# A change to a kernel

A Trainium2 kernel in raw Bass. Each change is traced through the code before it is run; then its result is given, and at the end why.

## The inputs

The reference program's inputs, by name, type and shape:

~~~text
L0_attn_x: float32 [4, 512, 128]
L0_attn_in_proj_w: float32 [512, 128]
L0_attn_in_proj_b: float32 [512]
L0_attn_conv_w: float32 [256, 1, 4]
L0_attn_conv_b: float32 [256]
L0_attn_dt_w: float32 [256, 256]
L0_attn_dt_b: float32 [256]
L0_attn_A_log: float32 [256, 16]
L0_attn_B_w: float32 [16, 256]
L0_attn_B_b: float32 [16]
L0_attn_C_w: float32 [16, 256]
L0_attn_C_b: float32 [16]
L0_attn_D: float32 [256]
L0_attn_out_w: float32 [128, 256]
L0_attn_out_b: float32 [128]
L0_ffn_gate_w: float32 [128, 8]
L0_ffn_gate_b: float32 [8]
L0_ffn_w1: float32 [8, 128, 512]
L0_ffn_b1: float32 [8, 512]
L0_ffn_w2: float32 [8, 512, 128]
L0_ffn_b2: float32 [8, 128]
L1_attn_w_qkv: float32 [128, 384]
L1_attn_w_proj: float32 [128, 128]
L1_attn_b_proj: float32 [128]
L1_attn_ln_gamma: float32 [128]
L1_attn_ln_beta: float32 [128]
L1_ffn_gate_w: float32 [8, 128]
L1_ffn_w1: float32 [8, 128, 704]
L1_ffn_w2: float32 [8, 704, 128]
L1_ffn_w3: float32 [8, 128, 704]
L2_attn_w_in: float32 [384, 128]
L2_attn_w_out: float32 [128, 128]
L2_attn_ln_gamma: float32 [128]
L2_attn_ln_beta: float32 [128]
L2_ffn_gate_w: float32 [128, 8]
L2_ffn_w1: float32 [8, 128, 64]
L2_ffn_b1: float32 [8, 64]
L2_ffn_w2: float32 [8, 64, 128]
L2_ffn_b2: float32 [8, 128]
L3_attn_qkv_w: float32 [384, 128]
L3_attn_qkv_b: float32 [384]
L3_attn_out_w: float32 [128, 128]
L3_attn_out_b: float32 [128]
L3_ffn_Wg: float32 [128, 16]
L3_ffn_W1: float32 [16, 128, 256]
L3_ffn_b1: float32 [16, 256]
L3_ffn_W2: float32 [16, 256, 128]
L3_ffn_b2: float32 [16, 128]
~~~

## The kernel

This version passes the check below. Parts that the changes do not touch are left out, as marked.

~~~python
from contextlib import ExitStack
import numpy as np
import concourse.bass as bass
from concourse import mybir
F32 = mybir.dt.float32
BF16 = mybir.dt.bfloat16
I32 = mybir.dt.int32
U32 = mybir.dt.uint32
ALU = mybir.AluOpType
ACT = mybir.ActivationFunctionType
AX = mybir.AxisListType
P = 128
NB = 4
T = 512
TB = T // P
NT = NB * TB
D = 128
INNER = 256
NST = 16
KC = 4
NH = 16
DH = D // NH
# ... lines 23 to 27 left out
E3, FF3 = 16, 256
CAP = 160
# ... lines 30 to 32 left out
VW = DH + 1
SLOPE_AT = 2 * ST * P + NT * P
QPARTS = (0, 0, 1, 1, 0, 2)
KPARTS = (0, 1, 0, 1, 2, 0)
NG = len(QPARTS)
# ... lines 38 to 115 left out
def constants():
# ... lines 117 to 130 left out
    after = (i[None, :] > i[:, None]).astype(f)
# ... lines 132 to 156 left out
    rope = blob([("cos", cos), ("sin", sin)])
# ... lines 158 to 160 left out
def score_units(kind):
    units_a, units_b, stages = [], [], []
    for g in range(QUADS):
        hs = range(4 * g, 4 * g + 4)
        if kind == "causal":
            for n, h in enumerate(hs):
                units_a.append([(h, 3, 0, 512), (h, 2, 512, 384), (h, 0, 896, 128)])
                units_b.append((len(stages), n, [(h, 0, 0, 512), (h, 1, 512, 384), (h, 3, 896, 128)]))
            stages.append((g, "x", len(units_b), 3))
            units_a.append([(h, 1, 256 * n, 256) for n, h in enumerate(by_parity(hs))])
# ... lines 171 to 187 stand in the diff
    out, waiting, u = [], [], 0
    while u < len(units) or waiting:
        if u < len(units):
            out.append(("b", u))
        u += 1
        for s, (g, _, end, parts) in enumerate(stages):
            if end == u:
                waiting += [(u + lag, ("pv", (s, k, k == parts - 1))) for k in range(parts)]
                if s + 1 == len(stages) or stages[s + 1][0] != g:
                    waiting.append((u + lag + 2, ("bc", g)))
        if waiting and (waiting[0][0] <= u or u > len(units)):
            out.append(waiting.pop(0)[1])
# ... lines 200 to 208 left out
class Links:
# ... lines 210 to 220 left out
    def add(self, ins):
        ins.then_inc(self.sem, 1)
        self.n += 1
        return ins
    def wait(self, n=None):
        self.eng.wait_ge(self.sem, self.base + (self.n if n is None else n))
    def link(self, ins):
        self.add(ins)
        self.wait()
KIND = {1: "causal", 2: "rope", 3: "alibi"}
# ... lines 231 to 267 left out
def program(nc, x_in, blobs, at, out, layers=(0, 1, 2, 3)):
    ctx = ExitStack()
    with ctx:
        def sb(name, shape, dt=F32):
            return ctx.enter_context(nc.sbuf_tensor(name, shape, dt))
# ... lines 273 to 275 left out
        wa = sb("weights_even", [P, max(wide["l0"], wide["l2"] + 2 * T, SLOPE_AT + NH * P // 2)])
# ... lines 277 to 283 left out
        scratch = sb("scratch", [P, 17408])
# ... lines 285 to 290 left out
        act_g = sb("gated", [P, T])
# ... lines 292 to 308 left out
        ps = ctx.enter_context(nc.psum_tensor("ps", [P, 8, 512], F32))
        PV, UP, YB, MI = 4, 5, 6, 7
# ... lines 311 to 316 left out
        rope = [wa[:, wide["l2"] + T * n:wide["l2"] + T * (n + 1)] for n in range(2)]
        slope = wa[:, SLOPE_AT:SLOPE_AT + NH * P // 2].bitcast(BF16)
        stack = [scratch[:, 2048 * n:2048 * (n + 1)].bitcast(BF16).rearrange("p (s t) -> p s t", t=T)
                 for n in range(4)]
        pt = [scratch[:, 8192 + 4096 * n:8192 + 4096 * (n + 1)].rearrange("p (i c) -> p i c", i=4) for n in range(2)]
        pty = scratch[:, 16384:17408].rearrange("p (i c) -> p i c", i=4)
        vf = [scratch[:, 8192 + 512 * n:8192 + 512 * (n + 1)] for n in range(4)]
        part = [scratch[:, 10240 + 768 * n:10240 + 768 * (n + 1)].bitcast(BF16).rearrange("p (k t) -> p k t", t=T)
                for n in range(4)]
        nm = scratch[0:16, 13312:13824].bitcast(BF16).rearrange("p (k t) -> p k t", t=T)
# ... lines 327 to 333 stand in the diff
        def take(n):
            nonlocal o
            o += n
            return scratch[:, o - n:o]
        l0 = {"xp": take(2 * (T + KC - 1)).rearrange("p (g t) -> p g t", g=2)}
        for n in ("xc", "xconv", "dt", "dtx", "zs", "y", "da0", "da1", "ub", "hs", "hc", "tmp"):
            l0[n] = take(2 * T).rearrange("p (g t) -> p g t", g=2)
        l0["bcf"] = take(T)
        l0["bcm"] = take(T // 2).bitcast(BF16)
        l0["bcs"] = take(T // 2).bitcast(BF16)
        l0["sel"] = take(2 * NST * P // 2).bitcast(BF16).rearrange("p (s m) -> p s m", m=P)
        assert o <= 17408, o
        parts_d = nc.dram_tensor("parts_scratch", [4, NH, NG, DH, T], BF16, kind="Internal").ap()
        max_d = nc.dram_tensor("max_scratch", [2, 2, NH // 2, T], BF16, kind="Internal").ap()
        slots_d = nc.dram_tensor("slots_scratch", [SLOTS + NT * P, D], F32, kind="Internal").ap()
        xe = wa[:, 0:SLOTS].rearrange("p (n d) -> p n d", d=P)
        xet = wa[:, SLOTS:2 * SLOTS]
        gs = wa[:, 2 * SLOTS:2 * SLOTS + NT * P].rearrange("p (n d) -> p n d", d=P)
        PART = 32
        ro = 0
        def route(*shape, rows_=P, dt=F32):
            nonlocal ro
            n = int(np.prod(shape)) * (2 if dt == BF16 else 4) // 4
            v = scratch[0:rows_, ro:ro + n]
            ro += n
            v = v if dt == F32 else v.bitcast(dt)
            return v if len(shape) == 1 else v.rearrange("p (a b) -> p a b", b=shape[1])
        r_parts = route(NT, 3 * PART)
        r_hot = route(NT, 3 * PART)
        r_partst = route(NT * P, rows_=3 * PART, dt=BF16)
        r_hott = route(NT * P, rows_=3 * PART, dt=BF16)
        r_lg, r_w, r_hot1 = route(NT, E3), route(NT, E3), route(NT, E3)
        r_b16 = route(2, NT * E3, dt=BF16)
        r_m8, r_fi = route(NT, 8), route(NT, 8)
        r_i8 = route(NT, 8, dt=U32)
        r_junk = route((NT + 1) * P, dt=BF16)
        r_v = route(9, NT)
        r_idx = route(NT, dt=I32)
# ... lines 372 to 389 left out
        before = {l: ("pre" if l == first else l - 1) for l in layers}
# ... lines 391 to 396 left out
        KA = {1: KROWS, 3: MROW}
# ... lines 398 to 448 left out
        def _(pe):
# ... lines 450 to 560 left out
            def pe_route():
# ... lines 562 to 564 left out
                for i in range(NT):
                    mm = pe.matmul(ps[:, YB, E3 * i:E3 * (i + 1)], xnt[:, P * i:P * (i + 1)], W(l, "gate_w"),
                                   start=(i == 0), stop=True, skip_group_check=True)
                mm.then_inc(q[l, "logits_ready"], 1)
                pe.wait_ge(q[l, "stack_built"], 1)
                for k, src in enumerate((r_parts, r_hot)):
                    for i in range(NT):
                        mm = pe.transpose(ps[0:3 * PART, 4 * k + i // 4, P * (i % 4):P * (i % 4 + 1)], src[:, i, :],
                                          eye)
                    mm.then_inc(q[l, "stack_turned"], 1)
                pe.wait_ge(q[l, "stack_parts"], 1)
                pe.wait_ge(q[l, "stack_hot"], 1)
                for i in range(NT):
                    if i >= 2:
                        pe.wait_ge(q[l, "ranked"], i - 1)
                    for c in range(TB):
                        mm = pe.matmul(ps[:, 4 * (i % 2) + c, :], r_hott[:, P * i:P * (i + 1)],
                                       r_partst[:, T * c:T * (c + 1)], start=True, stop=True)
# ... lines 583 to 612 left out
                pe.wait_ge(q[l, "expert_out"], E3)
# ... lines 614 to 621 left out
            def attention_layer(l):
                kind = KIND[l]
                ua, ub, st = units[l]
# ... lines 625 to 627 left out
                def queries_keys(b):
                    pe.wait_ge(q[l, "xb_ready"], start[l, "xb_ready"] + b + 1)
                    pe.wait_ge(q[l, "exp_done"], start[l, "exp_done"] + b * NUB[l] + 2)
# ... lines 631 to 641 left out
                def heads(b):
                    if l != layers[-1]:
                        pe.wait_ge(xnt_ready[l], b + 1)
                    def scores_a(u):
# ... lines 646 to 652 left out
                        for h, j, col, n in ua[u]:
                            p0, s = head(h)
                            bank, c0 = base + col // 512, col % 512
                            o_ = ps[:, bank, c0:c0 + n]
                            lhs = stack[0][p0:p0 + KA[l], s, P * j:P * (j + 1)]
# ... lines 658 to 679 left out
                    def scores_b(u):
# ... lines 681 to 683 left out
                                pe.wait_ge(q[l, "evac_done"], start[l, "evac_done"] + len(names) * (b + 1))
                            else:
                                pe.wait_ge(q[l, "max_in"], start[l, "max_in"] + 32 * (b + 1))
                                pe.wait_ge(q[l, "max_parts"], start[l, "max_parts"] + b + 1)
# ... lines 688 to 695 stand in the diff
                            bank, c0 = base + col // 512, col % 512
                            o_ = ps[:, bank, c0:c0 + n]
                            first_ = bank not in begun
# ... lines 699 to 706 stand in the diff
                            if l == 1:
                                pe.matmul(o_, ks, qs[:, P * c:T], start=first_, stop=True, skip_group_check=True)
                                mm = pe.matmul(o_[:, 0:P], eyeb, W("c16", "mask_b"), start=False, stop=True,
                                               skip_group_check=True)
                            elif l == 2:
                                mm = pe.matmul(o_, ks, qs, start=True, stop=True)
# ... lines 713 to 722 left out
                    def values(s, part):
                        g, what, end, parts = st[s]
                        first_ = part == 0 and (s == 0 or st[s - 1][0] != g)
                        if part == 0:
                            pe.wait_ge(q[l, "exp_done"], start[l, "exp_done"] + b * NUB[l] + end + 2)
# ... lines 728 to 730 left out
                                pe.wait_ge(q[l, "values_ready"], start[l, "values_ready"] + b + 1)
                        if what == "x":
                            regions = [(0, 0, 0, 512, pt[g % 2]), (1, 128, 512, 384, pt[g % 2]), (3, 384, 896, 128, pt[g % 2])]
# ... lines 734 to 744 stand in the diff
                        if part == parts - 1:
                            mm.then_inc(q[l, "pv_done"], 1)
                    def denominators(g):
# ... lines 748 to 794 left out
            pe.sem_inc(q[0, "pv_done"], 2)
# ... lines 796 to 810 left out
        def _(act):
            al = sem("scalar_own")
            own = Links(act, al)
            def take_xnt(l, b):
                act.wait_ge(xn_turned[l], b + 1)
                act.activation(xnt[:, span(b)], ps[:, MI, :], ACT.Copy).then_inc(xnt_ready[l], 1)
            def gate_exp(l, b):
                act.wait_ge(q[l, "gate_diff"], start[l, "gate_diff"] + b + 1)
                if l == 2:
                    act.activation(cw2[:, :, 0:9], cw[:, :, 0:9], ACT.Exp).then_inc(q[l, "gate_exp"], 1)
                else:
                    act.activation(gd[:, 1, :], gd[:, 0, :], ACT.Exp).then_inc(q[l, "gate_exp"], 1)
            def hidden(l, b, f):
                act.wait_ge(q[l, "up_ready"], start[l, "up_ready"] + b * NF[l] + f + 1)
                if l == 1:
                    act.activation(act_t[:, :], ps[:, UP, :], ACT.Tanh, scale=0.5).then_inc(q[l, "tanh_done"], 1)
# ... lines 827 to 831 left out
            def gate_tanh(l, b):
# ... lines 833 to 836 left out
                act.activation(act_t[:, :], gs[:, bass.ds(b * TB, TB), :] if l == 3 else facc[:, :, :], ACT.Tanh, scale=0.5).then_inc(q[l, "fgate_ready"], 1)
            def layer0():
                l = 0
                act.wait_ge(s_w[0], 32)
                act.activation(small[:, 16:48], W(l, "a_log"), ACT.Exp).then_inc(q[l, "a_exp"], 1)
                act.wait_ge(dn_set, 1)
                with act.Fori(0, NB) as b:
# ... lines 844 to 848 left out
                    for g in range(2):
                        act.wait_ge(q[l, "proj_ready"], start[l, "proj_ready"] + NPROJ[l] * b + g + 3)
                        act.activation(l0["zs"][:, g, :], ps[:, 2 + g, :], ACT.Identity,
                                       bias=small[:, 10 + g:11 + g], scale=0.5).then_inc(q[l, "zbias_ready"], 1)
# ... lines 853 to 876 left out
                    def decay(s):
                        for g in range(2):
                            act.wait_ge(q[l, "da_free"], 2 * NST * b + 2 * s + g + 1)
                            act.activation(l0[f"da{s % 2}"][:, g, :], l0["dt"][:, g, :], ACT.Exp,
                                           scale=small[:, 16 + NST * g + s:17 + NST * g + s])\
# ... lines 882 to 891 left out
                    own.close("act0")
            def act_route():
                l = 3
                act.wait_ge(q[l, "logits_shifted"], 1)
                act.activation(r_w[:, :, :], r_w[:, :, :], ACT.Exp).then_inc(q[l, "logits_exp"], 1)
                act.wait_ge(q[l, "stack_turned"], 1)
                act.activation(r_partst, ps[0:3 * PART, 0:4, :], ACT.Copy).then_inc(q[l, "stack_parts"], 1)
                for n in range(ST // 4):
                    act.wait_ge(q[l, "slots_turning"], n + 1)
                    act.activation(xet[:, T * n:T * (n + 1)], ps[:, n % 4, :], ACT.Copy)\
                       .then_inc(q[l, "slots_turned"], 1)
                for e in range(E3):
                    act.wait_ge(q[l, "expert_up"], e + 1)
                    if e >= 2:
                        act.wait_ge(q[l, "expert_down"], e - 1)
                    for c in range(2):
                        ins = act.activation(hid[:, e % 2, CAP * c:CAP * (c + 1)],
                                             ps[:, 4 + e % 2, CAP * c:CAP * (c + 1)], ACT.Gelu_apprx_tanh,
                                             bias=W(l, "b1")[:, 2 * e + c:2 * e + c + 1])
                    ins.then_inc(q[l, "expert_hidden"], 1)
# ... lines 912 to 915 left out
            def attention_layer(l):
                rs = float(DH) ** -0.5
                _, ub, st = units[l]
# ... lines 919 to 921 left out
                def queries_keys(b):
                    act.wait_ge(q[l, "pv_done"], start[l, "pv_done"] + b * NS[l] + 2)
                    for c in range(EV[l]):
                        act.wait_ge(q[l, "proj_ready"], start[l, "proj_ready"] + NPROJ[l] * b + c + 1)
                        isq = c % 2 == 0
                        if l == 3:
                            ins = act.activation(vf[c], ps[:, c, :], ACT.Identity, scale=rs if isq else 1.0,
                                                 bias=small[:, 48:49] if isq else W(l, "bk"))
                        else:
                            ins = act.activation(vf[c], ps[:, c, :], ACT.Copy, scale=rs if isq else 1.0)
                        ins.then_inc(q[l, "evac_done"], 1)
                def heads(b):
# ... lines 934 to 945 stand in the diff
                                act.wait_ge(q[l, "pv_done"], start[l, "pv_done"] + b * NS[l] + s - 1)
                        elif n == 0:
                            act.wait_ge(q[l, "pv_done"], start[l, "pv_done"] + b * NS[l] + s + 1)
                        src = ps[:, 2 * (u % 2):2 * (u % 2) + 2, :]
                        if what == "y":
                            dst, src = pty[:, :, :], src.rearrange("p k (i c) -> p (k i) c", c=256)
                        elif what == "x":
# ... lines 953 to 955 left out
                        act.activation(dst, src, ACT.Exp).then_inc(q[l, "exp_done"], 1)
# ... lines 957 to 962 left out
                    act.activation(ot[:, :], ps[:, PV, :], ACT.Copy).then_inc(q[l, "heads_ready"], 1)
# ... lines 964 to 979 left out
            act.sem_inc(q[0, "exp_done"], 2)
            for n in ("pre",) + tuple(layers):
                act.sem_inc(xnt_ready[n], 1)
            for b in range(NB):
                act.wait_ge(xn_turned["pre"], b + 1)
                act.activation(xnt[:, T * b:T * (b + 1)], ps[:, b, :], ACT.Copy).then_inc(xnt_ready["pre"], 1)
# ... lines 986 to 988 left out
        def _(dve):
            own = Links(dve, dl)
            tt, stt, ts, cp = dve.tensor_tensor, dve.scalar_tensor_tensor, dve.tensor_scalar, dve.tensor_copy
            def moments(src, l, n):
# ... lines 993 to 997 left out
                for j in range(TB):
                    ins = dve.bn_aggr(mv[:, j, :], stat[:, j, :])
                ins.then_inc(var_ready[l], 1)
# ... lines 1001 to 1009 left out
            def gates(l, b, count):
                n = NE[l]
                dve.wait_ge(q[l, "proj_ready"], start[l, "proj_ready"] + count)
                src = ps[:, YB, 0:16 * TB].rearrange("p (j e) -> p j e", e=16)[:, :, 0:n]
# ... lines 1014 to 1016 left out
                else:
                    cp(lg[:, :, 0:n], src).then_inc(q[l, "gate_seen"], 1)
# ... lines 1019 to 1026 left out
                if l == 2:
                    own.add(tt(cw[:, :, 0:8], lg[:, :, 0:8], m8[:, :, 0:1].to_broadcast([P, TB, 8]), ALU.subtract))
                    tt(cw[:, :, 8:9], m8[:, :, 1:2], m8[:, :, 0:1], ALU.subtract).then_inc(q[l, "gate_diff"], 1)
                else:
                    tt(gd[:, 0, :], m8[:, :, 1], m8[:, :, 0], ALU.subtract).then_inc(q[l, "gate_diff"], 1)
                own.wait()
                own.link(cp(fi[:, :, :], i8[:, :, :]))
            def weights(l, b):
# ... lines 1035 to 1060 left out
                cp(cwt[0:n, :], ps[0:n, MI, :]).then_inc(q[l, "cwt_ready"], 1)
                dve.wait_ge(q[l, "bias_ready"], start[l, "bias_ready"] + b + 1)
                cp(facc[:, :, :], ps[:, MI, :].rearrange("p (j d) -> p j d", j=TB)).then_inc(q[l, "bias_seen"], 1)
            def gated(b, f):
# ... lines 1065 to 1069 left out
                stt(dst, act_g[:, :], 0.5, ps[:, MI, :], ALU.mult, ALU.mult).then_inc(q[l, "hidden_ready"], 1)
            def mix(l, b, f):
                for n, (e, _, _, _, _, last) in enumerate(DG[l][f]):
# ... lines 1073 to 1083 left out
                    for j in range(TB):
                        yj = ps[:, YB, P * j:P * (j + 1)]
                        if l == 1 and e == 0:
                            ins = ts(facc[:, j, :], yj, cw[:, j, e:e + 1], None, ALU.mult)
                        else:
                            ins = stt(facc[:, j, :], yj, cw[:, j, e:e + 1], facc[:, j, :], ALU.mult, ALU.add)
                    ins.then_inc(q[l, "y_free"], 1)
            def combine(l, b):
# ... lines 1092 to 1097 left out
                ins = stt(xv, sa[:, :, :], 0.5, xv, ALU.mult, ALU.add)
# ... lines 1099 to 1101 left out
                else:
                    ins.then_inc(q[l, "layer_done"], 1)
            def spread_rows(v):
                return v.unsqueeze(1).to_broadcast([P, TB, v.shape[1]])
            def layer0():
# ... lines 1107 to 1117 left out
                with dve.Fori(0, NB) as b:
# ... lines 1119 to 1126 left out
                    for k in range(1, KC):
                        for g in range(2):
                            own.wait(n0 + 2 * (k - 1) - 1 + g)
                            ins = stt(l0["xc"][:, g, :], l0["xp"][:, g, k:k + T], small[:, KC * g + k:KC * g + k + 1],
                                      l0["xc"][:, g, :], ALU.mult, ALU.add)
                            if k == KC - 1:
                                ins.then_inc(q[l, "conv_ready"], 1)
# ... lines 1134 to 1177 left out
                            dve.tensor_tensor_scan(l0["hs"][:, g, :], l0[f"da{s % 2}"][:, g, :], l0["ub"][:, g, :],
                                                   0.0, ALU.mult, ALU.add).then_inc(q[l, "da_free"], 1)
# ... lines 1180 to 1202 left out
            def dve_route():
# ... lines 1204 to 1214 left out
                tt(r_w[:, :, :], r_lg[:, :, :], r_m8[:, :, 0:1].to_broadcast([P, NT, E3]), ALU.subtract)\
                    .then_inc(q[l, "logits_shifted"], 1)
                own.wait()
                own.link(cp(r_fi[:, :, :], r_i8[:, :, :]))
                io = iota[:, 0:E3].unsqueeze(1).to_broadcast([P, NT, E3])
                own.add(tt(r_hot1[:, :, :], io, r_fi[:, :, 0:1].to_broadcast([P, NT, E3]), ALU.is_equal))
                dve.wait_ge(q[l, "logits_exp"], 1)
                own.link(dve.tensor_reduce(r_v[:, 8, :], r_w[:, :, :], AX.X, ALU.add))
                own.link(dve.reciprocal(r_v[:, 0, :], r_v[:, 8, :]))
                for k in range(3):
                    own.add(cp(r_hot[:, :, PART * k:PART * k + E3], r_hot1[:, :, :]))
                own.link(tt(r_w[:, :, :], r_hot1[:, :, :], r_v[:, 0, :].unsqueeze(2).to_broadcast([P, NT, E3]),
                            ALU.mult))
                high = r_b16[:, 0, :].rearrange("p (i e) -> p i e", e=E3)
                mid = r_b16[:, 1, :].rearrange("p (i e) -> p i e", e=E3)
                own.link(cp(high, r_w[:, :, :]))
                own.add(cp(r_parts[:, :, 0:E3], high))
                own.link(tt(r_w[:, :, :], r_w[:, :, :], high, ALU.subtract))
                own.link(cp(mid, r_w[:, :, :]))
                own.add(cp(r_parts[:, :, PART:PART + E3], mid))
                own.wait()
                tt(r_parts[:, :, 2 * PART:2 * PART + E3], r_w[:, :, :], mid, ALU.subtract)\
                    .then_inc(q[l, "stack_built"], 1)
                dve.wait_ge(q[l, "stack_turned"], 2)
                cp(r_hott.rearrange("p (k c) -> p k c", k=4), ps[0:3 * PART, 4:8, :]).then_inc(q[l, "stack_hot"], 1)
                def slots(g):
                    dve.wait_ge(q[l, "ranked"], TB * (g + 1))
                    t = slice(TB * g, TB * (g + 1))
                    v = [r_v[:, k, t] for k in range(9)]
                    drop = W("c32", "drop")[:, t]
                    own.add(tt(v[4], v[1], v[2], ALU.add))
                    own.link(stt(v[5], r_fi[:, t, 0], float(CAP), drop, ALU.mult, ALU.subtract))
# ... lines 1247 to 1251 left out
                    cp(r_idx[:, t], v[5]).then_inc(q[l, "index_ready"], 1)
                for i in range(NT):
# ... lines 1254 to 1258 left out
                    if i:
                        own.add(ts(r_junk[:, 0:P * i], row[:, 0:P * i], mine, 0.0, ALU.is_ge, ALU.add,
                                   accum_out=r_v[:, 1, i:i + 1]))
                    own.add(ts(r_junk[:, P * i:NT * P], row[:, P * i:NT * P], mine, 0.0, ALU.is_gt, ALU.add,
                               accum_out=r_v[:, 2, i:i + 1]))
                    own.wait()
                    stt(r_junk[:, NT * P:], row[:, P * i:P * (i + 1)], mine, W("c32", "lower"), ALU.is_equal, ALU.mult,
                        accum_out=r_v[:, 3, i:i + 1]).then_inc(q[l, "ranked"], 1)
# ... lines 1267 to 1273 left out
            def attention_layer(l):
                ua, ub, st = units[l]
# ... lines 1276 to 1278 left out
                if l == first:
                    own.add(dve.memset(vx[:, :, :], 0.0))
                    own.wait()
# ... lines 1282 to 1287 stand in the diff
                    own.add(ts(small[:, 48:49], W(l, "bq"), float(DH) ** -0.5, None, ALU.mult))
                own.wait()
                own.straight()
                if l == 3:
                    dve_route()
                def queries_keys(b):
                    dve.wait_ge(xnt_ready[before[l]], b + 2)
                    ts(xb[:, :], xnt[:, span(b)], 1.0, None, ALU.mult).then_inc(q[l, "xb_ready"], 1)
                    def parts(v, k):
                        rest = act_g[:, :] if l == 2 else vf[v]
                        if l == 2 and k:
                            dve.wait_ge(q[l, "parts_ready"], start[l, "parts_ready"] + 4 * b + k)
                        own.link(cp(part[k][:, 0, :], vf[v]))
                        own.link(tt(rest, vf[v], part[k][:, 0, :], ALU.subtract))
                        own.link(cp(part[k][:, 1, :], rest))
                        tt(part[k][:, 2, :], rest, part[k][:, 1, :], ALU.subtract).then_inc(q[l, "parts_ready"], 1)
                    if l == 2:
                        for k in range(4):
                            dve.wait_ge(q[l, "evac_done"], start[l, "evac_done"] + EV[l] * b + k + 1)
                            if k >= 2:
                                dve.wait_ge(q[l, "parts_ready"], start[l, "parts_ready"] + 4 * b + k)
                                own.add(tt(act_g[:, :], vf[k - 2], rope[0], ALU.mult))
                                own.link(tt(vf[k], vf[k], rope[1], ALU.mult))
                                own.link(tt(vf[k], vf[k], act_g[:, :], ALU.add))
                            parts(k, k)
                    else:
                        for k in range(2):
                            dve.wait_ge(q[l, "evac_done"], start[l, "evac_done"] + EV[l] * b + k + 1)
                            parts(k, k)
                def values_gate(b):
                    dve.wait_ge(q[l, "proj_ready"], start[l, "proj_ready"] + NPROJ[l] * b + EV[l] + 1)
                    pv_in = ps[:, PV, :].rearrange("p (j h d) -> p j h d", j=TB, d=DH)
                    for j in range(TB):
                        if l == 3:
                            ins = tt(vx[:, j, 0:NH * VW].rearrange("p (h d) -> p h d", d=VW)[:, :, 0:DH], pv_in[:, j], W(l, "bv").rearrange("p (h d) -> p h d", d=DH),
                                     ALU.add)
                        else:
                            ins = cp(vx[:, j, 0:NH * VW].rearrange("p (h d) -> p h d", d=VW)[:, :, 0:DH], pv_in[:, j])
                        if j == TB - 1:
                            ins.then_inc(q[l, "values_ready"], 1)
# ... lines 1328 to 1330 left out
                def heads(b):
                    def column(h):
                        return (h % 2) * (NH // 2) + h // 2
                    def maxima(u):
# ... lines 1335 to 1337 left out
                        if l == 3:
                            h, j = ua[u][0][0], ua[u][0][1]
                            ins = dve.tensor_reduce(mx[:, j:j + 2, column(h)], ps[:, base:base + 2, :], AX.X, ALU.max,
                                                    negate=True)
                        elif len(ua[u]) == 4:
                            g = ua[u][0][0] // 4
                            dst = mx[:, 1, :].rearrange("p (a s) -> p a s", a=2)[:, :, 2 * g:2 * g + 2]
                            ins = dve.tensor_reduce(dst, ps[:, base:base + 2, :].rearrange("p k (i c) -> p k i c", c=256),
                                                    AX.X, ALU.max, negate=True)
                        else:
                            for h, j, col, n in ua[u]:
                                c = column(h)
                                ins = dve.tensor_reduce(mx[:, j, c:c + 1], flat[:, col:col + n], AX.X, ALU.max,
                                                        negate=True)
                        ins.then_inc(q[l, "a_free"], 1)
                    for what, n in schedule(l):
# ... lines 1354 to 1362 left out
                        elif what == "mx":
                            dve.wait_ge(q[l, "max_turned"], start[l, "max_turned"] + b + 1)
                            own.link(cp(nm[:, 0, :], ps[0:NH, 0, :]))
                            tt(nm[:, 1, :], ps[0:NH, 0, :], nm[:, 0, :], ALU.subtract).then_inc(q[l, "max_parts"], 1)
                        elif what == "pv":
                            s, _, last = n
                            if last and (s + 1 == NS[l] or st[s + 1][0] != st[s][0]):
                                dve.wait_ge(q[l, "pv_done"], start[l, "pv_done"] + b * NS[l] + s + 3)
                                cp(ot[:, :], ps[:, PV, :]).then_inc(q[l, "head_copied"], 1)
# ... lines 1372 to 1379 stand in the diff
                def projection(b):
                    dve.wait_ge(q[l, "attn_ready"], start[l, "attn_ready"] + b + 1)
                    pj = ps[:, PV, :].rearrange("p (j d) -> p j d", j=TB)
# ... lines 1383 to 1417 left out
            for t in range(NT):
                ins = dve.bn_aggr(mv0[:, t, :], stat0[:, t, :])
            ins.then_inc(var_ready["pre"], 1)
            dve.wait_ge(rstd_ready["pre"], 1)
            for t in range(NT):
                ins = ts(xn[:, t, :], x[:, t, :], mv0[:, t, 0:1], rstd0[:, t:t + 1], ALU.subtract, ALU.mult)
                if t % TB == TB - 1:
                    ins.then_inc(xn_ready["pre"], 1)
# ... lines 1426 to 1429 left out
        def _(pool):
# ... lines 1431 to 1482 left out
        def _(sp):
            def load_weights(l):
# ... lines 1485 to 1487 left out
                src = blobs[f"l{l}"]
                sp.dma_start(base[:, 0:cut], src[:, 0:cut]).then_inc(s_w[l], 16)
                sp.dma_start(base[:, cut:n], src[:, cut:n]).then_inc(s_w[l], 16)
                if l == 2:
                    sp.dma_start(wa[:, n:n + 2 * T], blobs["rope"]).then_inc(s_w[l], 16)
            def sp_route():
                l = 3
                slots = slots_d[0:SLOTS, :].rearrange("(n p) d -> p n d", p=P)
                sp.wait_ge(q[l, "zeros_ready"], 1)
                sp.dma_start(slots, xe[:, :, :]).then_inc(q[l, "zeros_out"], 16)
                sp.wait_ge(xn_ready[before[l]], NB)
                sp.dma_start(slots_d[SLOTS:, :].rearrange("(n p) d -> p n d", p=P), xn[:, :, :])\
                  .then_inc(q[l, "zeros_out"], 16)
                sp.wait_ge(q[l, "scattered"], 16 * NT)
                sp.dma_start(xe[:, :, :], slots).then_inc(q[l, "slots_in"], 16)
                sp.wait_ge(q[l, "slots_turned"], 2 * (ST // 4))
                sp.dma_start(slots, xe[:, :, :]).then_inc(q[l, "slots_out"], 16)
            sp.dma_start(x[:, :, :], x_in_v).then_inc(s_x, 16)
            sp.dma_start(c32[:, :], blobs["c32"]).then_inc(s_c32, 16)
            sp.dma_start(c16[:, :], blobs["c16"]).then_inc(s_c16, 16)
            if 0 in layers:
                sp.dma_start(l0["sel"], blobs["sel"].rearrange("p (s m) -> p s m", m=P)).then_inc(s_sel, 16)
# ... lines 1510 to 1512 left out
            for i, l in enumerate(layers):
                if i:
                    sp.wait_ge(xn_ready[l - 1], NB)
# ... lines 1516 to 1524 left out
                if l == 3:
                    sp.dma_start(slope, blobs["slope"]).then_inc(q[l, "rows_ready"], 16)
                def stacks(b):
                    order = range(len(OPERANDS[l]))
                    reads = 0
                    for n in range(len(order) + 1):
                        if n < len(order):
                            k = order[n]
                            sp.wait_ge(q[l, "parts_ready"], start[l, "parts_ready"] + len(order) * b + n + 1)
                            for j, pn in enumerate(KPARTS if k % 2 else QPARTS):
                                sp.dma_start(parts_d[k, :, j], part[k][:, pn, :]).then_inc(q[l, f"parts{k}_out"], 16)
                        if not n:
                            continue
                        k = order[n - 1]
                        sp.wait_ge(q[l, f"parts{k}_out"], start[l, f"parts{k}_out"] + 16 * NG * (b + 1))
                        for s in ((1, 2) if (l == 3 and k == 1) else (k,)):
                            for par in range(2):
                                sp.dma_start(stack[s][64 * par:64 * par + KROWS, :, :],
                                             parts_d[k, par::2].rearrange("p j d t -> (j d) p t"))\
# ... lines 1544 to 1546 left out
                    sp.wait_ge(q[l, "stacks_ready"], start[l, "stacks_ready"] + 16 * 2 * NSTK[l] * (b + 1))
                    wait_done(sp, 2)
                    if l == 2:
                        sp.wait_ge(q[l, "rotated_ready"], 64 * (b + 1))
                        wait_done(sp, 2)
                def maxima(b):
                    sp.wait_ge(q[l, "max_parts"], start[l, "max_parts"] + b + 1)
                    sp.dma_start(max_d.rearrange("k a s t -> (a s) k t"), nm[:, :, :])\
                      .then_inc(q[l, "max_out"], 16)
                    sp.wait_ge(q[l, "max_out"], start[l, "max_out"] + 16 * (b + 1))
# ... lines 1557 to 1559 left out
                    sp.wait_ge(q[l, "max_in"], start[l, "max_in"] + 32 * (b + 1))
                    wait_done(sp, 2)
                def result(b):
                    sp.wait_ge(q[l, "layer_done"], b + 1)
# ... lines 1564 to 1580 left out
            sp.wait_ge(s_out, 16 * NB)
# ... lines 1582 to 1598 left out
~~~

## The check

Each version is built for the chip and then run in the instruction-level simulator with its race detector on. The run must end, and the outputs must be finite and agree with the reference within bounds. A version can fail by a data race, a semaphore race, a deadlock, NaN or inf, wrong values, a read of memory that it has not written, or a refusal by the build. The simulator fills memory that was never written with NaN and refuses most reads of bytes that still belong to an earlier tile.

## Change 1, to the kernel above

~~~diff
--- before.py
+++ after.py
@@ -171,17 +171,13 @@
             units_b.append((len(stages), 0, [(h, 2, 256 * n, 256) for n, h in enumerate(by_parity(hs))]))
             stages.append((g, "y", len(units_b), 1))
         else:
-            sums = [[(h, 2 * jp, 0, 512), (h, 2 * jp + 1, 512, 512)] for h in hs for jp in range(2)]
-            if kind == "rope" and g == 0:
-                units_b += [(None, 0, unit) for unit in sums]
-            for cp in range(2):
+            halves = [(cp, tag) for tag in ("sum", "") for cp in range(2)] if kind == "rope" else [(0, ""), (1, "")]
+            for cp, tag in halves:
                 for n, h in enumerate(hs):
                     unit = [(h, 2 * cp, 0, 512), (h, 2 * cp + 1, 512, 512)]
                     units_a.append(unit)
-                    if kind == "rope" and g:
-                        units_b.append((None, 0, sums[4 * cp + n]))
                     units_b.append((len(stages), n, unit))
-                stages.append((g, cp, len(units_b), 2))
+                stages.append((g, (cp, tag), len(units_b), 2))
     return units_a, units_b, stages
 def b_items(kind, lag=2):
     _, units, stages = score_units(kind)
@@ -327,7 +323,7 @@
         vx = sb("values", [P, TB, NH * VW + 32])
         ot = sb("head_out", [P, T])
         rcp = sb("reciprocals", [P, TB, 4])
-        dens = sb("denominators", [P, TB, NH])
+        ones = sb("count_column", [P, 32])
         on = sb("heads_out", [P, TB, D])
         mx = sb("neg_max", [P, TB, NH])
         o = 0
@@ -688,8 +684,8 @@
                         pe.wait_ge(q[l, "exp_done"], start[l, "exp_done"] + b * NUB[l] + u + 1)
                         base, begun = 2 * (u % 2), set()
                         stage, number, regions = ub[u]
-                        plain = stage is None
-                        if l == 2 and stage == 0 and number == 0:
+                        plain = l == 2 and st[stage][1][1] == "sum"
+                        if l == 2 and stage == 2 and number == 0:
                             pe.wait_ge(q[l, "rotated_ready"], 64 * (b + 1))
                         for h, c, col, n in regions:
                             p0, s = head(h)
@@ -699,8 +695,8 @@
                             begun.add(bank)
                             rows_ = KROWS if l == 2 else KALL
                             if plain:
-                                mm = pe.matmul(o_, stack[0][p0:p0 + rows_, s, P * c:P * (c + 1)],
-                                               stack[1][p0:p0 + rows_, s, :], start=True, stop=True)
+                                mm = pe.matmul(o_, stack[1][p0:p0 + rows_, s, P * c:P * (c + 1)],
+                                               stack[0][p0:p0 + rows_, s, :], start=True, stop=True)
                                 continue
                             qs = stack[2 if l == 2 else 0][p0:p0 + rows_, s, :]
                             ks = stack[3 if l == 2 else 1][p0:p0 + rows_, s, P * c:P * (c + 1)]
@@ -734,11 +730,11 @@
                         elif what == "y":
                             regions = [(2, 256, 0, 256, pty)]
                         else:
-                            regions = [(2 * what + n, 0, 512 * n, 512, pt[s % 2]) for n in range(2)]
+                            regions = [(2 * what[0] + n, 0, 512 * n, 512, pt[s % 2]) for n in range(2)]
                         for c, q0, col, n, buf in regions[part:part + 1]:
                             for i in range(4):
                                 h = 4 * g + i
-                                lhs = vx[:, c, VW * h:VW * h + 32]
+                                lhs = ones[:, :] if what[-1] == "sum" else vx[:, c, VW * h:VW * h + 32]
                                 slot = by_parity(range(4)).index(i) if what == "y" else i
                                 mm = pe.matmul(ps[32 * i:32 * i + 32, PV, q0:q0 + n], lhs, buf[:, slot, col:col + n],
                                                start=first_, stop=True, skip_group_check=True)
@@ -934,12 +930,6 @@
                     def probabilities(u):
                         act.wait_ge(q[l, "b_ready"], start[l, "b_ready"] + b * NUB[l] + u + 1)
                         s, n, regions = ub[u]
-                        if s is None:
-                            for h, j, col, _ in regions:
-                                bank = ps[:, 2 * (u % 2) + col // 512, :]
-                                ins = act.activation(bank, bank, ACT.Exp, accum_out=dens[:, j, h:h + 1])
-                            ins.then_inc(q[l, "exp_done"], 1)
-                            return
                         g, what = st[s][:2]
                         if n == 0 and what == "x":
                             if g >= 2:
@@ -1282,6 +1272,9 @@
                 elif l == 1:
                     own.add(dve.memset(vx[:, :, :], 0.0))
                     own.wait()
+                if l == 2:
+                    own.link(dve.memset(ones[:, :], 0.0))
+                    own.add(dve.memset(ones[:, DH:VW], 1.0))
                 own.add(dve.memset(vx[:, :, 0:NH * VW].rearrange("p j (h d) -> p j h d", d=VW)[:, :, :, DH:VW],
                                    0.0 if l == 2 else 1.0))
                 if l == 3:
@@ -1372,8 +1365,7 @@
                         elif what == "bc":
                             dve.wait_ge(q[l, "den_ready"], start[l, "den_ready"] + b * QUADS + n + 1)
                             four = ps[:, PV, :].rearrange("p (j i c) -> p j i c", j=TB, i=4)
-                            own.link(dve.reciprocal(rcp[:, :, :], dens[:, :, 4 * n:4 * (n + 1)] if l == 2
-                                                    else four[:, :, :, DH]))
+                            own.link(dve.reciprocal(rcp[:, :, :], four[:, :, :, DH]))
                             tt(on[:, :, 32 * n:32 * (n + 1)].rearrange("p j (i c) -> p j i c", i=4), four[:, :, :, 0:DH],
                                rcp[:, :, :].unsqueeze(3).to_broadcast([P, TB, 4, DH]), ALU.mult)\
                                 .then_inc(q[l, "pv_free"], 1)
~~~

### Trace

1. Hunks in order.
 - `score_units`: for "rope" the separate `sums` units go. Each quad now has four halves, (0,"sum"), (1,"sum"), (0,""), (1,""), each a normal stage with a tuple tag. "alibi" gets tags (0,""), (1,"").
 - Allocation: `dens` [P,4,16] fp32 goes and `ones` [P,32] fp32 comes.
 - `scores_b`: `plain` now comes from the stage tag, and the `rotated_ready` wait moves from stage 0 to stage 2.
 - Plain matmul: `stack[1]` becomes stationary and `stack[0]` moving.
 - `values`: `what[0]` picks the chunk, and `ones` is stationary for sum stages.
 - `probabilities`: the in-place exp with `accum_out=dens` and its early `return` go.
 - DVE setup: memsets of `ones`.
 - "bc": the reciprocal always reads `four[:, :, :, DH]`.

2. Counts. Rope `units_b` before: 8 sums + 8 units per quad, 64 in all. After: 4 halves x 4 heads x 4 quads = 64. Stages go from 8 to 16, each giving one `pv_done` from `if part == parts - 1`. `units_a` for rope doubles to 64, but `KA = {1: KROWS, 3: MROW}` has no entry for layer 2, so `scores_a` cannot run there. Where `NS` and `start` are computed is left out; no printed line uses a literal 8.

3. Does the arithmetic hold? The old plain product gave [query, key] and summed along the free axis. The new one gives [key chunk c, 512 queries], and `ones` has 1.0 only in column `DH:VW` = 8. Row 32i+8 of PV therefore collects the sum over keys. Sum stages cover c = 0,1 then 2,3. `vx` has column DH at 0.0 for layer 2, so value stages add nothing to row 8, while `ones` adds nothing to rows 0-7. `first_` is true only in the first stage of a quad, so the other three accumulate. The transposed column is `four[:, :, i, 8]`, which is what the reciprocal reads. The numbers agree.

4. Is `ones` written before PE reads it? The zero memset is linked, the 1.0 memset is added, and `own.wait()` follows before `queries_keys`. `xb_ready` is incremented later on DVE, and PE waits for it in its own `queries_keys(b)`. Closed. Both matmul operands are fp32 SBUF tensors with K = 128. Space shrinks by 256 - 128 = 128 bytes per partition.

5. Can the queues deadlock? Exp of stage s at n = 0 waits `pv_done` for s+1; with the initial 2 this means stages up to s-2. In `b_items`, stage 0 ends at u = 4, its parts come at u = 6 and 7, and b(8) is issued after both. Exp of unit 8 (stage 2) needs stage 0 done, which it is. Middle: stage 3 ends at 16, parts at 18 and 19, "bc" at 20. Stage 4 parts follow at 22 and 23. Last: after u = 64 the remainder drains. No cycle.

6. Is the rotated stack present when read? Stages 0 and 1 are sums and read stacks 0 and 1 only; b(8) is stage 2, number 0, and waits `rotated_ready` 64*(b+1). PE runs later units after it. Closed for the stacks themselves.

7. The moved wait also stood ahead of every exp output into `pt` for layer 2. The old sum units wrote back to PSUM (`act.activation(bank, bank, ...)`), and the first write to `pt` came from stage 0, after `rotated_ready`. Now unit 0 of a sum stage reaches the common `act.activation(dst, src, ACT.Exp)`, and `values` reads the sums from `pt[s % 2]`. What else lives there? `pt[0]` is scratch columns 8192-12288 and `pt[1]` is 12288-16384. `vf[0..3]` hold 8192-10240. `part[n]` starts at 10240 + 768n: `part[2]` is 11776-12544, `part[3]` is 12544-13312.

8. Who still uses those bytes while units 0-7 run? SP's `stacks(b)` for k = 2 waits `parts_ready` 3, then issues six DMAs out of `part[2]` counted on `parts2_out`; then it waits `parts1_out` and issues the load of `stack[1]`. For n = 3 it waits `parts_ready` 4, issues six DMAs from `part[3]`, waits `parts2_out`, and loads `stack[2]`. At n = 4 it waits `parts3_out` and loads `stack[3]`. Thus `stack[1]` can land before the `part[2]` reads end and before the `part[3]` DMAs are even issued. The Trainium skill on DMA says nothing orders DMAs across engines except the completion semaphore.

9. What does ACT wait for before these writes? `b_ready` for the unit, and at n = 0 `pv_done` of 1 for stage 0 and 2 for stage 1, both met by the initial `sem_inc(..., 2)`. PE for u = 0 waits `evac_done`, plus left-out lines; the separate SP counts make `stacks_ready` and `rotated_ready` distinct (the latter 64 = two stacks x two DMAs x 16). Only `rotated_ready` implies `parts2_out` and `parts3_out`, and PE now meets it at u = 8.

10. By number, taking slot n of 1024 columns as `values` reads it: unit 3 fills 11264-12288, over `part[2]`; unit 4 (stage 1, n = 0) fills 12288-13312, over the tail of `part[2]` and all of `part[3]`. These writes have no order against the SP reads. DVE's k = 3 pass, which reads `vf[1]` and rewrites `vf[3]`, may likewise be exposed to units 0 and 1. An ACT `gate_exp` ahead of `heads` could order that DVE work, its place being left out, but it would not order the outgoing DMAs.

11. Could the first two pv parts save it? Their `values_ready` wait comes after b(5) in the PE order, too late for exp units 3 and 4, and it says nothing of the DMAs.

12. Weighing: counts, arithmetic, `ones` and slots hold. The fault met first is the unordered ACT write into `pt` over `part[2]`/`part[3]`, still read by DMA in layer 2. It is missing order in every batch, so a detector should report it before any wrong number is compared. The forecast is a data race.

Verdict before the run: it fails with a data race (chance of passing: 6 in 100).

### Result

The version failed with a data race.

~~~text
RaceCondition: Single-core race (core 0)
WRITE(scratch) without proper synchronization with prior op READ(scratch) that updates parts3_out to 96, but this WRITE only waited on parts3_out >= 0. The prior op is SDMA packets on HWDGE queue of SP (qSPDynamicHW) engines 0,1,2,3,4,5,6,7,8,9,10,11,12,13,14,15 (#120 on engine 0).
Prior Instruction I-9733 :  SP DMACopy out=[dt.bfloat16@parts_scratch_set+1200128:[[24576, 16], [512, 8], [1, 512]]] in=[dt.bfloat16@scratch_set+25088:[[34816, 128], [1, 1], [1, 512]]] queue=qSPDynamicHW mode=Copy oob_is_err=True cce_op=AluOpType.bypass single_packet=False ant_dge_precooked=False  update:S[parts3_out]+=16
Current Instruction I-5262 : ACT Activation wait:S[pv_done]>=R[Activation_tmp_5259] out=[dt.float32@scratch_set+12288:[[17408, 128], [1, 1024]]] in=[dt.float32@ps_set:[[4096, 128], [1, 1024]], 0, 1, 0] func=ActivationFunctionType.Exp  update:S[exp_done]++1
~~~

## Trying a fix

Step 10 found it: the write at scratch column 12288 is unit 4's exp, and the read at bf16 offset 25088, column 12544, is `part[3]` leaving under `parts3_out`, complete at 96. The moved `rotated_ready` wait exposed it; ACT must wait before unit 0, leaving PE's early sums intact.

~~~diff
--- before.py
+++ after.py
@@ -932,4 +932,7 @@
                         s, n, regions = ub[u]
                         g, what = st[s][:2]
+                        if l == 2 and u == 0:
+                            for k in (2, 3):
+                                act.wait_ge(q[l, f"parts{k}_out"], start[l, f"parts{k}_out"] + 16 * NG * (b + 1))
                         if n == 0 and what == "x":
                             if g >= 2:
~~~

Both counts are full, 96 per batch, so every outgoing read ends before the first `pt` write; `parts3_out` also follows DVE's k = 3 pass over `vf`. The DMAs need only evacuations ACT has already issued, so no cycle appears. The next batch's increments follow later evacuations, hence these waits. Stacks 2 and 3 keep PE's wait at stage 2. The remaining risk is a hidden fault in left-out lines or in the new sums. Chance of passing: 86 in 100.

The patched version passed the check.

The run confirms that the two waits close the race and bring no deadlock, on a simulator and not on a chip. They cure it. Unit 0's exp gives up its overlap with the `part[3]` DMAs, and PE keeps only units 0 and 1 ahead. "The moved `rotated_ready` wait exposed it": that wait stands at unit 8 in both versions; the first `pt` write moved. The `parts2_out` wait is not proven needed. Testing `stage == 0` on PE is another place.

## Why change 1 failed

The rule: a write over bytes that a DMA reads must be ordered after those reads; for an engine's write, the DMA's full completion count gives that order, waited for directly or through a wait that implies it. The Trainium skill's DMA page gives the completion semaphore as the ordering a kernel author has between DMAs; the same applies to a DMA read and a later engine write.

Before the change the eight quad-0 sum units wrote back to PSUM, so the first `pt` write came after `rotated_ready` at unit 8. That wait implied the outgoing reads had ended, because SP loads `stack[3]` only after they have. A chip could send overwritten key parts to `stack[3]`; how often is not run.

The trace in hindsight. The forecast of a data race was right, by the real cause. Step 7 decided it, seeing that the wait had guarded every `pt` write; steps 8 to 10 gave the pair, though the wait that the trace calls moved stands at unit 8 in both versions.

Step 10 also listed unit 3 over `part[2]` and units 0 and 1 over `vf`; the message names only unit 4. For `part[2]`, step 8 passes over one order: SP issues the `stack[1]` load behind those DMAs, and within one ring a later packet's write comes after an earlier packet's read. If PE's left-out lines wait for that load, as is likely, the pair is covered wherever both use the same rings. `part[3]` leaves after that load and gets nothing from it.

The patched version waits for both counts before unit 0. Steps 5 and 9 rested partly on left-out lines (`schedule`, other PE waits, and the line that says which stack loads raise `rotated_ready`, read here from its count of 64); the message's `parts3_out >= 0` settles step 9 for `part[3]`.

To carry over. When a change puts a write ahead of a wait that used to precede it, or sends an early stage's output into a buffer that aliases staging memory, list every reader of those bytes and find which completion count that wait had covered.
